# A change to a kernel

A Trainium2 kernel in raw Bass. Each change is traced through the code before it is run; then its result is given, and at the end why.

## The inputs

From the reference program:

~~~python
kernel_name = 'mk_adj_resnorm_d2_adj_r2_5b0937'
~~~

The reference program's inputs, by name, type and shape:

~~~text
x: float32 [16, 512, 128]
adj: float32 [512, 512]
L0_gnn_W1: float32 [256, 128]
L0_gnn_b1: float32 [256]
L0_gnn_g1: float32 [256]
L0_gnn_be1: float32 [256]
L0_gnn_W2: float32 [128, 256]
L0_gnn_b2: float32 [128]
L0_gnn_g2: float32 [128]
L0_gnn_be2: float32 [128]
L1_gnn_alpha_train: float32 [512]
L1_gnn_w: float32 [128, 128]
L1_gnn_d: float32 [128]
L1_gnn_fc_in_w: float32 [128, 128]
L1_gnn_fc_in_b: float32 [128]
~~~

## The kernel

This version passes the check below. Parts that the changes do not touch are left out, as marked.

~~~python
from contextlib import ExitStack
from math import comb
import concourse.bass as bass
from concourse import mybir
F32 = mybir.dt.float32
F32R = mybir.dt.float32r
ALU = mybir.AluOpType
ACT = mybir.ActivationFunctionType
AX = mybir.AxisListType
P = 128
EPS = 1e-5
STEPS = 8
DT = 1.0 / STEPS
def gnn_kernel(nc, x, adj, W1, b1, g1, be1, W2, b2, g2, be2, alpha, w, d, fin_w, fin_b, out):
    B, N, D = x.shape
    H = W1.shape[0]
    T = N // P
    FH = H // P
    GB = 4
    NG = B // GB
# ... lines 21 to 24 left out
    with ExitStack() as ctx:
# ... lines 26 to 34 left out
        zT = at("zT", 0, [P, FH, B, N])
        oT = zT[:, 0]
# ... lines 37 to 40 left out
        diag_t = at("diag_t", 56, [P, T, P])
        A_sum = at("A_sum", 54, [P, N])
        junk = at("junk", 44, [P, T, N])
        UT_hi = at("UT_hi", 32, [P, 2, 3, N], F32R)
        UT_lo = at("UT_lo", 44, [P, 2, 3, N], F32R)
        x1_hi = at("x1_hi", 56, [P, 2, N], F32R)
        x1_lo = at("x1_lo", 60, [P, 2, N], F32R)
        PT_hi = at("PT_hi", 64, [P, T, N], F32R)
        PT_lo = at("PT_lo", 72, [P, T, N], F32R)
        P2_hi = at("P2_hi", 80, [P, T, N], F32R)
        P2_lo = at("P2_lo", 88, [P, T, N], F32R)
        Ah_hi = at("Ah_hi", 96, [P, T, N], F32R)
        Ah_lo = at("Ah_lo", 104, [P, T, N], F32R)
        P3_hi = at("P3_hi", 96, [P, T, N], F32R)
        P3_lo = at("P3_lo", 104, [P, T, N], F32R)
        Pn_hi = at("Pn_hi", 112, [P, T, T, P], F32R)
        Pn_lo = at("Pn_lo", 120, [P, T, T, P], F32R)
        Z2_hi = at("Z2_hi", 112, [P, T, GB, D], F32R)
        Z2_lo = at("Z2_lo", 120, [P, T, GB, D], F32R)
        X_hi = at("X_hi", 128, [P, 2, N], F32R)
# ... lines 61 to 63 left out
        A_n = at("A_n", 144, [P, T, N])
        h_hi = at("h_hi", 128, [P, 2, FH, 2, N], F32R)
        h_lo = at("h_lo", 144, [P, 2, FH, 2, N], F32R)
        V_hi = at("V_hi", 128, [P, T, GB * D], F32R)
        V_lo = at("V_lo", 136, [P, T, GB * D], F32R)
        Z01 = at("Z01", 144, [P, T, GB, 2, D])
        Pn_32 = at("Pn_32", 152, [P, T, T, P])
        X = at("X", 160, [P, 4, N])
# ... lines 72 to 75 left out
        Z2 = at("Z2", 201, [P, T, D])
        V_32 = at("V_32", 168, [P, 2, GB * D])
        y_out = at("y_out", 172, [P, T, GB, D])
        G_hi = at("G_hi", 181.5, [P, 3, 3, D], F32R)
        G_lo = at("G_lo", 186, [P, 3, 3, D], F32R)
        ZB = at("ZB", 190.5, [P, T, 3 * D])
# ... lines 82 to 86 left out
        ident = at("ident", 200.5, [P, P])
# ... lines 88 to 93 left out
        vecT = at("vecT", 204, [P, 16])
        st1 = at("st1", 204.25, [P, FH, B, 6])
        st2 = at("st2", 205, [P, B, 6])
        c_row = at("c_row", 201, [P, N])
        ones_c = at("ones_c", 205.5, [P, 2])
# ... lines 99 to 101 left out
        c_hl = at("c_hl", 206.5, [P, T, 2], F32R)
# ... lines 103 to 105 left out
        B1, G1, BE1, B2, G2, BE2, DV, FB = 0, 2, 4, 6, 7, 8, 9, 10
# ... lines 107 to 111 left out
        mvx, sdx, rsx, nmx = small2[:, 0:8], small2[:, 8:12], small2[:, 12:16], small2[:, 16:20]
        c2, ms, sq_warm = small2[:, 20:24], small2[:, 24:28], small2[:, 28:29]
        mvy, sdy, rsy, nmy = ([small3[:, 20 * i + a:20 * i + z] for i in range(2)]
                              for a, z in ((0, 8), (8, 12), (12, 16), (16, 20)))
        wide = [ctx.enter_context(nc.psum_tensor(f"banks{2 * i}", [P, 2, 512], F32)) for i in range(4)]
        bank = [wide[i // 2][:, i % 2] for i in range(8)]
        def sem(name):
            return ctx.enter_context(nc.semaphore(name))
        adj_in, vec_in, w_in, w12_in, f_in, alpha_in = (sem(n) for n in (
            "adj_in", "vec_in", "w_in", "w12_in", "f_in", "alpha_in"))
        x_in = [sem(f"x_in{i}") for i in range(4)]
        out_sent = [sem(f"out_sent{t}") for t in range(T)]
        id_zero, id_ready, consts_ready = sem("id_zero"), sem("id_ready"), sem("consts_ready")
        vec_tr, w_tr, w12_tr, vec_ready, wT_ready, W_hi_ready, W_ready = (sem(n) for n in (
# ... lines 126 to 131 stand in the diff
        R_mm, R_ready = sem("R_mm"), sem("R_ready")
        X_hi_ready, X_split, agg_done, ag_hi_ready, agg_split = (sem(n) for n in (
            "X_hi_ready", "X_split", "agg_done", "ag_hi_ready", "agg_split"))
        z_done, z_stored, bn_link, bn_sq, bn_sd = (sem(n) for n in ("z_done", "z_stored", "bn_link", "bn_sq", "bn_sd"))
        bn1_ready, bn2_ready = sem("bn1_ready"), sem("bn2_ready")
        h_ready, h_hi_ready, h_hi_act, h_split, o_done, o_stored = (sem(n) for n in (
            "h_ready", "h_hi_ready", "h_hi_act", "h_split", "o_done", "o_stored"))
        PT_tr, PT_hi_ready, PT_ready = sem("PT_tr"), sem("PT_hi_ready"), sem("PT_ready")
        P2_mm, P2_hi_ready, P2_ready = sem("P2_mm"), sem("P2_hi_ready"), sem("P2_ready")
        P3_mm, P3_hi_ready, P3_ready = sem("P3_mm"), sem("P3_hi_ready"), sem("P3_ready")
        F_mm, F_evac = sem("F_mm"), sem("F_evac")
        G_hi_ready, G_ready = sem("G_hi_ready"), sem("G_ready")
        c_link, c2_mm, c2_row, c2_ready = sem("c_link"), sem("c2_mm"), sem("c2_row"), sem("c2_ready")
        zb_link, ZB_ready = sem("zb_link"), sem("ZB_ready")
# ... lines 146 to 154 stand in the diff
        HEAD = 4
# ... lines 156 to 161 stand in the diff
        def _(sp):
            sp.dma_start(al_in, alpha.rearrange("(p t) -> p t", t=T)).then_inc(alpha_in, 16)
            sp.dma_start(A_n[:], adj_v).then_inc(adj_in, 16)
# ... lines 165 to 177 left out
            with sp.Fori(1, B // 4) as i:
                for s in range(4):
                    sp.wait_ge(X_split, i * 4 + (s - 3))
                    sp.dma_start(X[:, s], x_v[i * 4 + s]).then_inc(x_in[s], 16)
# ... lines 182 to 197 stand in the diff
        def _(pool):
            pool.memset(ident[:], 0.0).then_inc(id_zero, 1)
            pool.memset(vec[:], 0.0).then_inc(id_zero, 1)
            pool.wait_ge(id_zero, 2)
            pool.affine_select(out=ident[:], in_=ident[:], compare_op=ALU.not_equal, fill=1.0, base=0,
                               pattern=[[-1, P]], channel_multiplier=1).then_inc(id_ready, 1)
            pool.memset(ones_c[:], 1.0)
# ... lines 205 to 210 stand in the diff
                                          c_n[:, t:t + 1], 1.0, ALU.mult, ALU.mult)
            last.then_inc(pool_link, 1)
            link += 1
# ... lines 214 to 258 left out
        def _(act):
            act.wait_ge(alpha_in, 16)
            act.activation(al, al_in, ACT.Sigmoid).then_inc(al_ready, 1)
            act.wait_ge(consts_ready, 1)
            act.activation(sq_warm, eps_t, ACT.Sqrt)
            act.wait_ge(adj_in, 16)
# ... lines 265 to 279 stand in the diff
            act.wait_ge(w12_tr, 1)
            act.activation(W1_hi[:], bank[5][:, 0:H], ACT.Copy)
            act.activation(W2_hi[:].rearrange("p f d -> p (f d)"), bank[5][:, H:2 * H], ACT.Copy).then_inc(W_hi_ready, 1)
            act.sem_inc(z_stored, 4)
            act.wait_ge(vec_ready, 1)
            def extra(key):
# ... lines 286 to 288 left out
                act.wait_ge(F_mm, j + 1)
                for m in range(3 * (j % 3), 3 * (j % 3) + 3):
                    k = STEPS - m
# ... lines 292 to 305 stand in the diff
                                   bias=vecT[:, B1 + f:B1 + f + 1]).then_inc(z_stored, 1)
                if head:
                    extra((b, "h"))
# ... lines 309 to 320 left out
            act.activation(v1e, mv1.rearrange("p (f two) -> p f two", two=2)[:, :, 1], ACT.Sqrt,
                           bias=eps_t).then_inc(bn_sd, 1)
            def relu(j, s):
                for f in (1, 0):
                    z = zT[:, f, bass.ds(j * 2, 2), :]
# ... lines 326 to 356 stand in the diff
            def affine(c, s):
                act.activation(y_T[:, s % 2], oT[:, c, :], ACT.Identity, bias=t2, scale=s2).then_inc(y_ready, 1)
            def root(c):
                act.wait_ge(x_mom, c + 1)
                act.activation(sdx, mvx.rearrange("p (t two) -> p t two", two=2)[:, :, 1], ACT.Sqrt,
                               bias=eps_t).then_inc(x_sd, 1)
            def normalize(c, s):
                act.wait_ge(x_norm, c + 1)
                for t in range(T):
                    part = X[:, s % 4, t * D:(t + 1) * D]
                    last = act.activation(part, part, ACT.Identity, bias=nmx[:, t:t + 1], scale=rsx[:, t:t + 1])
                last.then_inc(x1_ready, 1)
            def x1_high(c, s):
# ... lines 370 to 379 stand in the diff
                    root(c + 1)
                u_high(c, s, 1)
# ... lines 382 to 392 stand in the diff
                    act.activation(V_hi[:, t], V_32[:, t % 2], ACT.Copy).then_inc(V_hi_ready, 1)
            def out_root(g, t):
                act.wait_ge(y_mom, g * T + (t + 1))
                act.activation(sdy[t % 2], mvy[t % 2].rearrange("p (t two) -> p t two", two=2)[:, :, 1], ACT.Sqrt,
                               bias=eps_t).then_inc(y_sd, 1)
            def out_normalize(g, t):
                act.wait_ge(y_norm, g * T + (t + 1))
                for s in range(GB):
                    part = y_out[:, t, s]
# ... lines 402 to 418 stand in the diff
            stage_u(1, 1)
            with act.Fori(0, NG - 1) as g:
                for s in range(GB):
                    stage_z(g * GB + s, s)
                    stage_u(g * GB + (s + 2), s + 2)
# ... lines 424 to 454 stand in the diff
            dve.reciprocal(dinv, sd).then_inc(dinv_ready, 1)
            dve.wait_ge(dinv_ready, 1)
            for t in (0, 2):
                dve.tensor_scalar(A2[:, t], A_n[:, t].rearrange("p (q u) -> p u q", u=T), dinv[:, t:t + 1],
# ... lines 459 to 469 left out
            dve.wait_ge(wT_ready, 1)
            dve.tensor_scalar(wTd[:], wT[:], d_cl, None, ALU.mult).then_inc(wT_ready, 1)
# ... lines 472 to 477 stand in the diff
                                                in1=c_d[:, t:t + 1], op0=ALU.mult, op1=ALU.add)
            last.then_inc(c_link, 1)
            dve.wait_ge(c_link, 1)
            dve.tensor_copy(c_hl[:, :, 0], c1).then_inc(c_link, 1)
# ... lines 482 to 489 left out
            dve.tensor_tensor(W1_lo[:], bank[5][:, 0:H], W1_hi[:].bitcast(F32), ALU.subtract).then_inc(W_ready, 1)
            dve.tensor_tensor(W2_lo[:].rearrange("p f d -> p (f d)"), bank[5][:, H:2 * H],
                              W2_hi[:].rearrange("p f d -> p (f d)").bitcast(F32), ALU.subtract).then_inc(W_ready, 1)
            dve.wait_ge(R_mm, 1)
# ... lines 494 to 500 stand in the diff
                if kind == "R":
                    a, z, n = powers[j]
# ... lines 503 to 518 stand in the diff
                if not more:
                    last.then_inc(bn_link, 1)
                if head:
                    extra((b, "h"))
            for s in range(HEAD):
                layer1(s, s, head=True)
# ... lines 525 to 536 stand in the diff
                last = dve.bn_aggr(mv1[:, 2 * f:2 * f + 2], st1[:, f].rearrange("p b k -> p (b k)"))
            last.then_inc(bn_sq, 1)
            pt_low(T - 1)
# ... lines 540 to 544 left out
            dve.tensor_tensor(ms[:, 0:FH], mv1.rearrange("p (f two) -> p f two", two=2)[:, :, 0], s1,
                              ALU.mult).then_inc(bn_link, 1)
            dve.wait_ge(bn_link, 5)
            dve.tensor_tensor(t1, vecT[:, BE1:BE1 + FH], ms[:, 0:FH], ALU.subtract).then_inc(bn1_ready, 1)
# ... lines 549 to 590 stand in the diff
            dve.reciprocal(rstd2, v2e).then_inc(bn_link, 1)
            dve.wait_ge(bn_link, 7)
            dve.tensor_tensor(s2, rstd2, vecT[:, G2:G2 + 1], ALU.mult).then_inc(bn_link, 1)
            dve.wait_ge(bn_link, 8)
            dve.tensor_tensor(ms[:, 2:3], mv2[:, 0:1], s2, ALU.mult).then_inc(bn_link, 1)
            dve.wait_ge(bn_link, 9)
# ... lines 597 to 603 stand in the diff
            def moments(c, s, x_wait):
                dve.wait_ge(x_in[s % 4], x_wait)
                dve.wait_ge(y_tr, c + 1)
                dve.tensor_tensor(X[:, s % 4], X[:, s % 4], bank[0], ALU.add).then_inc(r_ready, 1)
# ... lines 608 to 616 left out
            def norm_scale(c):
                dve.wait_ge(x_sd, c + 1)
                dve.reciprocal(rsx, sdx).then_inc(x_rstd, 1)
                dve.wait_ge(x_rstd, c + 1)
                dve.scalar_tensor_tensor(out=nmx, in0=mvx.rearrange("p (t two) -> p t two", two=2)[:, :, 0],
                                         scalar=-1.0, in1=rsx, op0=ALU.mult, op1=ALU.mult).then_inc(x_norm, 1)
            def x1_low(c, s):
                dve.wait_ge(x1_hi_ready, c + 1)
# ... lines 625 to 659 stand in the diff
                dve.tensor_tensor(V_lo[:, t], V_32[:, t % 2], V_hi[:, t].bitcast(F32),
                                  ALU.subtract).then_inc(V_split, 1)
            def stage_v(g):
                for t in range(T):
                    if t >= 2:
                        dve.wait_ge(V_split, g * T + (t - 1))
                    dve.wait_ge(V_done, g * T + (t + 1))
                    dve.tensor_tensor(V_32[:, t % 2].rearrange("p (s d) -> p s d", d=D),
                                      bank[6 + t % 2].rearrange("p (s d) -> p s d", d=D), Z01[:, t, :, 1],
                                      ALU.add).then_inc(V_sum, 1)
                    if t:
                        v_low(g, t - 1)
                v_low(g, T - 1)
            def out_scale(g, t):
                dve.wait_ge(y_sd, g * T + (t + 1))
                dve.reciprocal(rsy[t % 2], sdy[t % 2]).then_inc(y_rstd, 1)
# ... lines 676 to 682 stand in the diff
                    dve.tensor_tensor(y_out[:, t], bank[6 + t % 2].rearrange("p (s d) -> p s d", d=D),
                                      Z01[:, t, :, 0], ALU.add).then_inc(q_ready, 1)
                    dve.wait_ge(q_ready, g * T + (t + 2))
                    for s in range(GB):
                        last = dve.bn_stats(st_y[:, s], y_out[:, t, s])
                    last.then_inc(ys_link, 1)
                    dve.wait_ge(ys_link, g * T + (t + 1))
                    dve.nop(nofuse=True)
# ... lines 691 to 705 stand in the diff
            with dve.Fori(0, NG - 1) as g:
                for s in range(GB):
                    stage_z(g * GB + s, s, (s > 0, s > 0))
                    stage_u(g * GB + (s + 2), s + 2, (g + (x2 + 1 + (s + 3) // 4)) * 16, carry=True)
                flush(g * GB + GB, GB)
                stage_v(g)
                stage_f(g)
            g = NG - 1
# ... lines 714 to 724 stand in the diff
                pe.matmul(dst, w_hi, m_hi, start=first, stop=False)
                pe.matmul(dst, w_hi, m_lo, start=False, stop=False)
                return pe.matmul(dst, w_lo, m_hi, start=False, stop=last)
# ... lines 728 to 769 left out
            def extra(key):
# ... lines 771 to 774 left out
                if kind == "R":
                    a, lhs, need = {2: (1, 1, 1), 3: (1, 2, 4), 5: (1, 4, 5)}[j]
# ... lines 777 to 804 left out
            for s in range(4):
# ... lines 806 to 818 left out
                elif s == 2:
                    pe.wait_ge(PT_ready, 1)
                    p_transposed(2)
            def power(dst, u, parts, src_hi, src_lo):
                for t in parts:
# ... lines 824 to 840 stand in the diff
                for e in range(2):
# ... lines 842 to 931 stand in the diff
                    stage_u(g * GB + (s + 2), s + 2)
                stage_v(g)
                stage_f(g)
            g = NG - 1
            for s in range(GB):
# ... lines 937 to 943 stand in the diff
def kernel(**inputs):
    import numpy as _np
# ... lines 946 to 958 left out
~~~

## The check

Each version is built for the chip and then run in the instruction-level simulator with its race detector on. The run must end, and the outputs must be finite and agree with the reference within bounds. A version can fail by a data race, a semaphore race, a deadlock, NaN or inf, wrong values, a read of memory that it has not written, or a refusal by the build. The simulator fills memory that was never written with NaN and refuses most reads of bytes that still belong to an earlier tile.

## Change 1, to the kernel above

~~~diff
--- before.py
+++ after.py
@@ -126,6 +126,7 @@
             "vec_tr", "w_tr", "w12_tr", "vec_ready", "wT_ready", "W_hi_ready", "W_ready"))
         A_sum_ready, cs_done, rs_ready, deg_link, deg_ready, sd_ready, dinv_ready = (sem(n) for n in (
             "A_sum_ready", "cs_done", "rs_ready", "deg_link", "deg_ready", "sd_ready", "dinv_ready"))
+        diag_ready = sem("diag_ready")
         A2_scaled, A2_ready, Ah_tr, Ah_hi_ready, Ah_ready = (sem(n) for n in (
             "A2_scaled", "A2_ready", "Ah_tr", "Ah_hi_ready", "Ah_ready"))
         al_ready, cn_ready, pool_link, Pn_ready = sem("al_ready"), sem("cn_ready"), sem("pool_link"), sem("Pn_ready")
@@ -146,9 +147,11 @@
         y_ready, y_tr, r_ready, xs_link, x_mom, x_sd, x_rstd, x_norm, x1_ready, x1_hi_ready, x1_split = (sem(n) for n in (
             "y_ready", "y_tr", "r_ready", "xs_link", "x_mom", "x_sd", "x_rstd", "x_norm", "x1_ready", "x1_hi_ready",
             "x1_split"))
+        x1_first = sem("x1_first")
         U_done, U_hi_ready, U_split = sem("U_done"), sem("U_hi_ready"), sem("U_split")
         Z_done, Z_stored, Z2_hi_ready, Z2_split = sem("Z_done"), sem("Z_stored"), sem("Z2_hi_ready"), sem("Z2_split")
         V_done, V_sum, V_hi_ready, V_split = sem("V_done"), sem("V_sum"), sem("V_hi_ready"), sem("V_split")
+        last_ready = sem("last_ready")
         F_done, q_ready, ys_link, y_mom, y_sd, y_rstd, y_norm, out_ready = (sem(n) for n in (
             "F_done", "q_ready", "ys_link", "y_mom", "y_sd", "y_rstd", "y_norm", "out_ready"))
         block = ctx.enter_context(nc.Block())
@@ -156,6 +159,9 @@
         PAIRS = B // 2
         EXTRA = {(0, "a"): ("R", 2), (0, "h"): ("R", 3), (1, "a"): ("R", 5), (1, "h"): ("F", 0), (2, "a"): ("F", 1),
                  (2, "h"): ("F", 2), (3, "a"): ("F", 3), (3, "h"): ("F", 4), (4, "h"): ("F", 5)}
+        U_bank = lambda j: bank[(0, 2, 3)[j]]
+        Z_bank = lambda t: bank[(4, 5, 1, 4)[t]]
+        P3_bank = lambda u: bank[(0, 2, 3, 6)[u]]
         PT_bank = lambda u: bank[7 - u % 2]
         extra_bank = lambda key: bank[6 + list(EXTRA).index(key) % 2]
         @block.sync
@@ -182,16 +188,19 @@
             for s in range(4):
                 sp.wait_ge(X_split, B - 3 + s)
                 sp.dma_start(X[:, s], x_v[s]).then_inc(x_in[s], 16)
-            def send(g):
-                for t in range(T):
-                    sp.wait_ge(out_ready, g * T + (t + 1))
+            def send(g, end=False):
+                for t in range(T):
+                    if end and t == T - 1:
+                        sp.wait_ge(last_ready, 1)
+                    else:
+                        sp.wait_ge(out_ready, g * T + (t + 1))
                     sp.dma_start(out_v[:, bass.ds(g * GB, GB), t, :], y_out[:, t]).then_inc(out_sent[t], 16)
             with sp.Fori(1, NG) as g:
                 for s in range(4):
                     sp.wait_ge(U_done, (g * 4 + (s - 3)) * 3)
                     sp.dma_start(X[:, s], x_v[g * 4 + s]).then_inc(x_in[s], 16)
                 send(g - 1)
-            send(NG - 1)
+            send(NG - 1, end=True)
             for t in range(T):
                 sp.wait_ge(out_sent[t], 16 * (NG + 1))
         @block.gpsimd
@@ -205,6 +214,11 @@
             pool.memset(eps_t, EPS).then_inc(consts_ready, 1)
             link = 0
             pool.wait_ge(adj_in, 16)
+            pool.wait_ge(id_ready, 1)
+            for t in range(T):
+                last = pool.tensor_tensor(diag_t[:, t], A_n[:, t].rearrange("p (q u) -> p u q", u=T)[:, t], ident[:],
+                                          ALU.mult)
+            last.then_inc(diag_ready, 1)
             pool.wait_ge(cn_ready, 2)
             for t in range(T):
                 last = pool.tensor_scalar(Pn_32[:, t], A_n[:, t].rearrange("p (q u) -> p u q", u=T),
@@ -265,15 +279,15 @@
             for t in range(T):
                 last = act.activation(junk[:, t], A_n[:, t], ACT.Copy, accum_out=rs[:, t:t + 1])
             last.then_inc(rs_ready, 1)
+            for b in range(2):
+                act.wait_ge(x_in[b], 16)
+                act.activation(X_hi[:, b], X[:, b], ACT.Copy).then_inc(X_hi_ready, 1)
             act.wait_ge(deg_ready, 1)
             act.activation(sd, deg, ACT.Sqrt).then_inc(sd_ready, 1)
             act.wait_ge(dinv_ready, 1)
             for t in (1, 3):
                 act.activation(A2[:, t], A_n[:, t].rearrange("p (q u) -> p u q", u=T), ACT.Copy,
                                scale=dinv[:, t:t + 1]).then_inc(A2_scaled, 1)
-            for b in range(2):
-                act.wait_ge(x_in[b], 16)
-                act.activation(X_hi[:, b], X[:, b], ACT.Copy).then_inc(X_hi_ready, 1)
             for t in range(T):
                 act.wait_ge(Ah_tr, t + 1)
                 act.activation(Ah_hi[:, t], bank[t], ACT.Copy, scale=dinv[:, t:t + 1]).then_inc(Ah_hi_ready, 1)
@@ -292,14 +306,19 @@
                     dst = G_32[:, k % 3, k // 3] if j < 3 else g_row[:, k % 3, (k // 3) * D:(k // 3 + 1) * D]
                     act.activation(dst, extra_bank(key)[:, (m % 3) * D:(m % 3 + 1) * D], ACT.Copy,
                                    scale=float(comb(STEPS, k))).then_inc(F_evac, 1)
-            def layer1(b, s, x_wait, more=True, head=False):
+            def agg_high(b, s):
                 act.wait_ge(agg_done, b + 1)
                 act.activation(ag_hi[:, s % 2], bank[s % 2], ACT.Copy).then_inc(ag_hi_ready, 1)
+            def layer1(b, s, x_wait, more=True, head=False):
+                if s != 3 or more:
+                    agg_high(b, s)
                 if more:
                     act.wait_ge(x_in[(s + 2) % 4], x_wait)
                     act.activation(X_hi[:, s % 2], X[:, (s + 2) % 4], ACT.Copy).then_inc(X_hi_ready, 1)
                 if head:
                     extra((b, "a"))
+                if s == 2 and not more:
+                    agg_high(B - 1, 3)
                 for f in range(FH):
                     act.wait_ge(z_done, b * FH + (f + 1))
                     act.activation(zT[:, f, b, :], bank[2 + FH * (s % 2) + f], ACT.Identity,
@@ -326,31 +345,40 @@
                     act.activation(z, z, ACT.Relu, bias=t1[:, f:f + 1], scale=s1[:, f:f + 1]).then_inc(h_ready, 1)
             def h_high(j, s):
                 act.wait_ge(h_ready, j * 2 + 1)
-                act.activation(h_hi[:, s, 1, 1], zT[:, 1, j * 2 + 1, :], ACT.Copy).then_inc(h_hi_act, 1)
+                act.nop(nofuse=True)
+                act.activation(h_hi[:, s, 1], zT[:, 1, bass.ds(j * 2, 2), :], ACT.Copy).then_inc(h_hi_act, 1)
             def store_o(j, s):
                 act.wait_ge(o_done, j + 1)
                 act.activation(oT[:, bass.ds(j * 2, 2), :], wide[2 + s][:], ACT.Identity,
                                bias=vecT[:, B2:B2 + 1]).then_inc(o_stored, 1)
             act.wait_ge(bn1_ready, 1)
             act.sem_inc(o_stored, 2)
+            def p2_high(t):
+                act.wait_ge(P2_mm, t + 1)
+                act.activation(P2_hi[:, t], bank[t], ACT.Copy).then_inc(P2_hi_ready, 1)
             for s in range(2):
                 relu(s, s)
                 h_high(s, s)
-            for t in range(T):
-                act.wait_ge(P2_mm, t + 1)
-                act.activation(P2_hi[:, t], bank[t], ACT.Copy).then_inc(P2_hi_ready, 1)
+                p2_high(s)
             def p3_high(t):
                 act.wait_ge(P3_mm, t + 1)
-                act.activation(P3_hi[:, t], bank[t], ACT.Copy).then_inc(P3_hi_ready, 1)
-            with act.Fori(0, PAIRS // 2 - 1) as i:
+                act.activation(P3_hi[:, t], P3_bank(t), ACT.Copy).then_inc(P3_hi_ready, 1)
+            def pairs(i, s):
+                relu(i * 2 + (s + 2), s)
+                store_o(i * 2 + s, s)
+                h_high(i * 2 + (s + 2), s)
+            for s in range(2):
+                pairs(0, s)
+                p2_high(s + 2)
+            with act.Fori(1, PAIRS // 2 - 1) as i:
                 for s in range(2):
-                    relu(i * 2 + (s + 2), s)
-                    store_o(i * 2 + s, s)
-                    h_high(i * 2 + (s + 2), s)
+                    pairs(i, s)
             store_o(PAIRS - 2, 0)
             p3_high(0)
-            p3_high(1)
-            store_o(PAIRS - 1, 1)
+            for e in range(2):
+                act.wait_ge(o_done, PAIRS + e)
+                act.activation(oT[:, B - 2 + e, :], wide[3][:, e], ACT.Identity,
+                               bias=vecT[:, B2:B2 + 1]).then_inc(o_stored, 1)
             act.wait_ge(bn_sq, 2)
             act.activation(v2e, mv2[:, 1:2], ACT.Sqrt, bias=eps_t).then_inc(bn_sd, 1)
             act.wait_ge(bn2_ready, 1)
@@ -370,10 +398,9 @@
                 act.wait_ge(x1_ready, c + 1)
                 act.activation(x1_hi[:, s % 2], X[:, s % 4], ACT.Copy).then_inc(x1_hi_ready, 1)
             def u_high(c, s, j):
-                act.wait_ge(U_done, c * 3 + (j + 1))
-                act.activation(UT_hi[:, s % 2, j], bank[1 + j], ACT.Copy).then_inc(U_hi_ready, 1)
+                act.wait_ge(U_done, c * 3 + (j + 2) % 3 + 1)
+                act.activation(UT_hi[:, s % 2, j], U_bank(j), ACT.Copy).then_inc(U_hi_ready, 1)
             def stage_u(c, s, nxt=True, nxt2=True):
-                u_high(c, s, 0)
                 if nxt2:
                     affine(c + 2, s)
                 if nxt:
@@ -382,11 +409,16 @@
                 if nxt:
                     normalize(c + 1, s + 1)
                 u_high(c, s, 2)
+                u_high(c, s, 0)
                 if nxt:
                     x1_high(c + 1, s + 1)
             def stage_z(c, s):
-                act.wait_ge(Z_stored, c * T + (T + 2))
+                act.wait_ge(Z_stored, c * T + (T + 4))
                 act.activation(Z2_hi[:, :, s % GB, :], Z2[:], ACT.Copy).then_inc(Z2_hi_ready, 1)
+            def stage_z_last():
+                for t in range(T):
+                    act.wait_ge(Z_stored, (B - 1) * T + (t + 5))
+                    act.activation(Z2_hi[:, t, GB - 1, :], Z2[:, t], ACT.Copy).then_inc(Z2_hi_ready, 1)
             def stage_v(g):
                 for t in range(T):
                     act.wait_ge(V_sum, g * T + (t + 1))
@@ -402,17 +434,22 @@
                     last = act.activation(part, part, ACT.Identity, bias=nmy[t % 2][:, s:s + 1],
                                           scale=rsy[t % 2][:, s:s + 1])
                 last.then_inc(out_ready, 1)
-            def stage_f(g):
-                for t in range(T):
+            def stage_f(g, end=False):
+                for t in range(T):
+                    if end and t == T - 1:
+                        out_normalize(g, t - 1)
                     out_root(g, t)
-                    if t:
+                    if t and not (end and t == T - 1):
                         out_normalize(g, t - 1)
-                out_normalize(g, T - 1)
+                if not end:
+                    out_normalize(g, T - 1)
             affine(0, 0)
             affine(1, 1)
+            p3_high(1)
+            root(0)
             p3_high(2)
-            root(0)
-            normalize(0, 0)
+            act.wait_ge(x1_first, 1)
+            act.sem_inc(x1_ready, 1)
             x1_high(0, 0)
             p3_high(3)
             stage_u(0, 0)
@@ -424,31 +461,27 @@
                 stage_v(g)
                 stage_f(g)
             g = NG - 1
-            for s in range(GB):
+            for s in range(GB - 1):
                 stage_z(g * GB + s, s)
                 if s < 2:
                     stage_u(g * GB + s + 2, s + 2, nxt=s < 1, nxt2=False)
+            stage_z_last()
             stage_v(g)
-            stage_f(g)
+            stage_f(g, end=True)
         @block.vector
         def _(dve):
             dve.wait_ge(adj_in, 16)
             dve.reduce_sum(A_sum[:], A_n[:].rearrange("p t m -> p m t"), AX.X).then_inc(A_sum_ready, 1)
-            dve.wait_ge(id_ready, 1)
-            for t in range(T):
-                last = dve.tensor_tensor(diag_t[:, t], A_n[:, t].rearrange("p (q u) -> p u q", u=T)[:, t], ident[:],
-                                         ALU.mult)
-            last.then_inc(deg_link, 1)
-            dve.wait_ge(deg_link, 1)
+            dve.wait_ge(diag_ready, 1)
             dve.reduce_sum(dg, diag_t[:], AX.X).then_inc(deg_link, 1)
             dve.wait_ge(rs_ready, 1)
-            dve.wait_ge(deg_link, 2)
+            dve.wait_ge(deg_link, 1)
             dve.tensor_tensor(cs, rs, dg, ALU.subtract).then_inc(deg_link, 1)
             dve.wait_ge(al_ready, 1)
             dve.tensor_scalar(c_n, al, DT * 0.5, None, ALU.mult).then_inc(cn_ready, 1)
             dve.tensor_scalar(c_d, al, -DT * 0.5, 1.0 - DT, ALU.mult, ALU.add).then_inc(cn_ready, 1)
             dve.wait_ge(cs_done, 1)
-            dve.wait_ge(deg_link, 3)
+            dve.wait_ge(deg_link, 2)
             dve.scalar_tensor_tensor(out=deg, in0=bank[4][:, 0:T], scalar=1.0, in1=cs, op0=ALU.add,
                                      op1=ALU.add).then_inc(deg_ready, 1)
             dve.wait_ge(sd_ready, 1)
@@ -472,6 +505,7 @@
             for b in range(2):
                 dve.wait_ge(X_hi_ready, b + 1)
                 dve.tensor_tensor(X_lo[:, b], X[:, b], X_hi[:, b].bitcast(F32), ALU.subtract).then_inc(X_split, 1)
+            dve.sem_inc(agg_split, 2)
             dve.wait_ge(cn_ready, 2)
             for t in range(T):
                 last = dve.scalar_tensor_tensor(out=c1[:, t:t + 1], in0=rs[:, t:t + 1], scalar=c_n[:, t:t + 1],
@@ -494,7 +528,6 @@
             dve.tensor_scalar(Rp[:, 1], bank[7][:, 0:D], DT, None, ALU.mult).then_inc(R_ready, 1)
             dve.tensor_scalar(Rp[:, 0], ident[:], 1.0, None, ALU.mult).then_inc(R_ready, 1)
             dve.tensor_scalar(b_bc[:], ident[:], 0.0, vecT[:, FB:FB + 1], ALU.mult, ALU.add).then_inc(R_ready, 1)
-            dve.sem_inc(agg_split, 2)
             powers = {2: (2, 3, 2), 3: (3, 5, 3), 5: (5, 9, 4)}
             def extra(key):
                 kind, j = EXTRA.get(key, ("", 0))
@@ -503,16 +536,26 @@
                     dve.wait_ge(R_mm, n)
                     dve.tensor_copy(Rp[:, a:z].rearrange("p m d -> p (m d)"),
                                     extra_bank(key)[:, 0:(z - a) * D]).then_inc(R_ready, 1)
-            def layer1(b, s, more=True, head=False):
+            def pt_low(t):
+                dve.wait_ge(PT_hi_ready, t + 1)
+                dve.tensor_tensor(PT_lo[:, t], PT_bank(t), PT_hi[:, t].bitcast(F32), ALU.subtract).then_inc(PT_ready, 1)
+            def agg_low(b, s):
                 dve.wait_ge(ag_hi_ready, b + 1)
                 dve.tensor_tensor(ag_lo[:, s % 2], bank[s % 2], ag_hi[:, s % 2].bitcast(F32),
                                   ALU.subtract).then_inc(agg_split, 1)
+            def layer1(b, s, more=True, head=False):
+                if s != 3 or more:
+                    agg_low(b, s)
                 if more:
                     dve.wait_ge(X_hi_ready, b + 3)
                     dve.tensor_tensor(X_lo[:, s % 2], X[:, (s + 2) % 4], X_hi[:, s % 2].bitcast(F32),
                                       ALU.subtract).then_inc(X_split, 1)
                 if head:
                     extra((b, "a"))
+                if s == 2 and not more:
+                    agg_low(B - 1, 3)
+                if not more:
+                    pt_low(s - 1)
                 for f in range(FH):
                     dve.wait_ge(z_stored, b * FH + (f + 1 + 4))
                     last = dve.bn_stats(st1[:, f, b, :], zT[:, f, b, :])
@@ -525,12 +568,9 @@
             with dve.Fori(1, B // 4 - 1) as i:
                 for s in range(4):
                     layer1(i * 4 + s, s)
-            def pt_low(t):
-                dve.wait_ge(PT_hi_ready, t + 1)
-                dve.tensor_tensor(PT_lo[:, t], PT_bank(t), PT_hi[:, t].bitcast(F32), ALU.subtract).then_inc(PT_ready, 1)
             for s in range(4):
-                if s:
-                    pt_low(s - 1)
+                if s == 1:
+                    pt_low(0)
                 layer1(B - 4 + s, s, more=s < 2)
             dve.wait_ge(bn_link, 2)
             for f in range(FH):
@@ -549,42 +589,46 @@
             def split_h(j, s, o_wait=None):
                 if o_wait is not None:
                     dve.wait_ge(o_done, o_wait)
-                dve.wait_ge(h_ready, j * 2 + 1)
-                dve.tensor_copy(h_hi[:, s, 1, 0], zT[:, 1, j * 2, :])
                 dve.wait_ge(h_ready, j * 2 + 2)
                 dve.tensor_copy(h_hi[:, s, 0], zT[:, 0, bass.ds(j * 2, 2), :]).then_inc(h_hi_ready, 1)
                 dve.wait_ge(h_hi_ready, j + 1)
-                dve.wait_ge(h_hi_act, j + 1)
                 for f in range(FH):
+                    if f == 1:
+                        dve.wait_ge(h_hi_act, j + 1)
                     last = dve.tensor_tensor(h_lo[:, s, f], zT[:, f, bass.ds(j * 2, 2), :],
                                              h_hi[:, s, f].bitcast(F32), ALU.subtract)
                 last.then_inc(h_split, 1)
-            def stats_o(j, s, end=False):
+            def stats_o(j, s):
                 dve.wait_ge(o_stored, j + 3)
                 for e in range(2):
-                    last = dve.bn_stats(st2[:, j * 2 + e, :], oT[:, j * 2 + e, :])
-                if end:
-                    last.then_inc(bn_link, 1)
-            split_h(0, 0)
-            dve.wait_ge(c2_mm, 1)
-            dve.tensor_copy(c_row[0:2], bank[6][0:2]).then_inc(c2_row, 1)
-            split_h(1, 1)
-            dve.wait_ge(c2_mm, 2)
-            dve.tensor_copy(c2, bank[7][:, 0:T]).then_inc(c2_ready, 1)
-            for t in range(T):
+                    dve.bn_stats(st2[:, j * 2 + e, :], oT[:, j * 2 + e, :])
+            def p2_low(t):
                 dve.wait_ge(P2_hi_ready, t + 1)
                 dve.tensor_tensor(P2_lo[:, t], bank[t], P2_hi[:, t].bitcast(F32), ALU.subtract).then_inc(P2_ready, 1)
+            for s in range(2):
+                split_h(s, s)
+                p2_low(s)
             def p3_low(t):
                 dve.wait_ge(P3_hi_ready, t + 1)
-                dve.tensor_tensor(P3_lo[:, t], bank[t], P3_hi[:, t].bitcast(F32), ALU.subtract).then_inc(P3_ready, 1)
-            with dve.Fori(0, PAIRS // 2 - 1) as i:
+                dve.tensor_tensor(P3_lo[:, t], P3_bank(t), P3_hi[:, t].bitcast(F32), ALU.subtract).then_inc(P3_ready, 1)
+            for s in range(2):
+                split_h(s + 2, s, s + 1)
+                stats_o(s, s)
+                p2_low(s + 2)
+            dve.wait_ge(c2_mm, 1)
+            dve.tensor_copy(c_row[0:2], bank[1][0:2]).then_inc(c2_row, 1)
+            with dve.Fori(1, PAIRS // 2 - 1) as i:
                 for s in range(2):
                     split_h(i * 2 + (s + 2), s, i * 2 + (s + 1))
                     stats_o(i * 2 + s, s)
+            dve.wait_ge(c2_mm, 2)
+            dve.tensor_copy(c2, bank[3][:, 0:T]).then_inc(c2_ready, 1)
             stats_o(PAIRS - 2, 0)
             p3_low(0)
-            p3_low(1)
-            stats_o(PAIRS - 1, 1, end=True)
+            for e in range(2):
+                dve.wait_ge(o_stored, PAIRS + 2 + e)
+                last = dve.bn_stats(st2[:, B - 2 + e, :], oT[:, B - 2 + e, :])
+            last.then_inc(bn_link, 1)
             dve.wait_ge(bn_link, 6)
             dve.bn_aggr(mv2, st2[:].rearrange("p b k -> p (b k)")).then_inc(bn_sq, 1)
             dve.wait_ge(bn_sd, 2)
@@ -597,7 +641,7 @@
             dve.tensor_tensor(t2, vecT[:, BE2:BE2 + 1], ms[:, 2:3], ALU.subtract).then_inc(bn2_ready, 1)
             dve.sem_inc(r_ready, 1)
             dve.sem_inc(U_split, 3)
-            dve.sem_inc(Z_stored, 2)
+            dve.sem_inc(Z_stored, 4)
             dve.sem_inc(q_ready, 1)
             for t in range(T):
                 dve.sem_inc(out_sent[t], 16)
@@ -625,35 +669,44 @@
                 dve.tensor_tensor(x1_lo[:, s % 2], X[:, s % 4], x1_hi[:, s % 2].bitcast(F32),
                                   ALU.subtract).then_inc(x1_split, 1)
             def u_low(c, s, j):
-                dve.wait_ge(U_hi_ready, c * 3 + (j + 1))
-                dve.tensor_tensor(UT_lo[:, s % 2, j], bank[1 + j], UT_hi[:, s % 2, j].bitcast(F32),
+                dve.wait_ge(U_hi_ready, c * 3 + (j + 2) % 3 + 1)
+                dve.tensor_tensor(UT_lo[:, s % 2, j], U_bank(j), UT_hi[:, s % 2, j].bitcast(F32),
                                   ALU.subtract).then_inc(U_split, 1)
             def stage_u(c, s, x_wait=None, carry=False):
-                u_low(c, s, 0)
                 if x_wait is not None:
                     moments(c + 1, s + 1, x_wait)
                     norm_scale(c + 1)
                 u_low(c, s, 1)
+                u_low(c, s, 2)
                 if not carry:
-                    u_low(c, s, 2)
+                    u_low(c, s, 0)
                     if x_wait is not None:
                         x1_low(c + 1, s + 1)
-            def stage_z(c, s, rest=(False, False)):
+            def z2_low_tile(t):
+                dve.wait_ge(Z2_hi_ready, B + t)
+                dve.tensor_tensor(Z2_lo[:, t, GB - 1, :], Z2[:, t], Z2_hi[:, t, GB - 1, :].bitcast(F32),
+                                  ALU.subtract).then_inc(Z2_split, 1)
+            def stage_z(c, s, rest=(False, False), end=False):
                 for t in range(T):
                     if t == 1 and rest[0]:
-                        u_low(c + 1, s + 1, 2)
+                        u_low(c + 1, s + 1, 0)
                     if t == 2 and rest[1]:
                         x1_low(c + 2, s + 2)
                     dve.wait_ge(Z_done, c * T + (t + 1))
-                    dve.tensor_tensor(Z01[:, t, s % GB].rearrange("p a d -> p (a d)"), bank[4 + t % 2][:, 0:2 * D],
+                    dve.tensor_tensor(Z01[:, t, s % GB].rearrange("p a d -> p (a d)"), Z_bank(t)[:, 0:2 * D],
                                       ZB[:, t, 0:2 * D], ALU.add)
-                    dve.tensor_tensor(Z2[:, t], bank[4 + t % 2][:, 2 * D:3 * D], ZB[:, t, 2 * D:3 * D],
+                    dve.tensor_tensor(Z2[:, t], Z_bank(t)[:, 2 * D:3 * D], ZB[:, t, 2 * D:3 * D],
                                       ALU.add).then_inc(Z_stored, 1)
+                    if end and t:
+                        z2_low_tile(t - 1)
+                if end:
+                    z2_low_tile(T - 1)
+                    return
                 dve.wait_ge(Z2_hi_ready, c + 1)
                 dve.tensor_tensor(Z2_lo[:, :, s % GB, :], Z2[:], Z2_hi[:, :, s % GB, :].bitcast(F32),
                                   ALU.subtract).then_inc(Z2_split, 1)
             def flush(c, s):
-                u_low(c + 1, s + 1, 2)
+                u_low(c + 1, s + 1, 0)
                 x1_low(c + 2, s + 2)
             def v_low(g, t):
                 dve.wait_ge(V_hi_ready, g * T + (t + 1))
@@ -676,7 +729,7 @@
                 dve.wait_ge(y_rstd, g * T + (t + 1))
                 dve.scalar_tensor_tensor(out=nmy[t % 2], in0=mvy[t % 2].rearrange("p (t two) -> p t two", two=2)[:, :, 0],
                                          scalar=-1.0, in1=rsy[t % 2], op0=ALU.mult, op1=ALU.mult).then_inc(y_norm, 1)
-            def stage_f(g):
+            def stage_f(g, end=False):
                 for t in range(T):
                     dve.wait_ge(F_done, g * T + (t + 1))
                     dve.wait_ge(out_sent[t], (g + 1) * 16)
@@ -691,15 +744,29 @@
                     for s in range(GB):
                         last = dve.bn_aggr(mvy[t % 2][:, 2 * s:2 * s + 2], st_y[:, s])
                     last.then_inc(y_mom, 1)
-                    if t:
+                    if t and not (end and t == T - 1):
                         out_scale(g, t - 1)
+                    if end and t == T - 2:
+                        out_scale(g, t)
                 out_scale(g, T - 1)
+                if end:
+                    dve.wait_ge(y_norm, NG * T)
+                    for s in range(GB):
+                        part = y_out[:, T - 1, s]
+                        last = dve.tensor_scalar(part, part, rsy[1][:, s:s + 1], nmy[1][:, s:s + 1], ALU.mult, ALU.add)
+                    last.then_inc(last_ready, 1)
             x2 = B // 4
             moments(0, 0, (x2 + 1) * 16)
+            p3_low(1)
+            norm_scale(0)
+            dve.wait_ge(x_norm, 1)
+            for t in range(T):
+                part = X[:, 0, t * D:(t + 1) * D]
+                last = dve.tensor_scalar(part, part, rsx[:, t:t + 1], nmx[:, t:t + 1], ALU.mult, ALU.add)
+            last.then_inc(x1_first, 1)
             p3_low(2)
-            norm_scale(0)
+            x1_low(0, 0)
             p3_low(3)
-            x1_low(0, 0)
             stage_u(0, 0, (x2 + 1) * 16)
             stage_u(1, 1, (x2 + 1) * 16)
             dve.wait_ge(ZB_ready, 1)
@@ -714,11 +781,11 @@
             for s in range(GB):
                 if s:
                     dve.wait_ge(Z2_split, g * GB + s)
-                stage_z(g * GB + s, s, (s in (1, 2), s == 1))
+                stage_z(g * GB + s, s, (s in (1, 2), s == 1), end=s == GB - 1)
                 if s < 2:
                     stage_u(g * GB + s + 2, s + 2, (x2 + NG) * 16 if s < 1 else None, carry=True)
             stage_v(g)
-            stage_f(g)
+            stage_f(g, end=True)
         @block.tensor
         def _(pe):
             def split_mm(dst, w_hi, w_lo, m_hi, m_lo, first, last):
@@ -824,17 +891,6 @@
                     last = split_mm(dst, Pn_hi[:, t, u], Pn_lo[:, t, u], src_hi[:, t], src_lo[:, t],
                                     t == 0, t == T - 1)
                 return last
-            pe.wait_ge(PT_ready, T)
-            pe.wait_ge(agg_split, B + 2)
-            for u in range(T):
-                if u == 2:
-                    pe.wait_ge(z_stored, FH * (B - 1) + 4)
-                power(bank[u], u, range(T), PT_hi, PT_lo).then_inc(P2_mm, 1)
-            pe.wait_ge(c_link, 3)
-            for t in range(T):
-                pe.matmul(bank[6][0:2], c_hl[:, t], PT_hi[:, t], start=t == 0, stop=False)
-                last = pe.matmul(bank[6][0:2], c_hl[:, t], PT_lo[:, t], start=False, stop=t == T - 1)
-            last.then_inc(c2_mm, 1)
             def project(j, s):
                 pe.wait_ge(h_split, j + 1)
                 pe.wait_ge(o_stored, j + 1)
@@ -842,90 +898,115 @@
                     for f in range(FH):
                         last = split_mm(wide[2 + s][:, e], W2_hi[:, f], W2_lo[:, f], h_hi[:, s, f, e],
                                         h_lo[:, s, f, e], f == 0, f == FH - 1)
+                    if j == PAIRS - 1 and e == 0:
+                        last.then_inc(o_done, 1)
                 last.then_inc(o_done, 1)
+            def p_square(u):
+                for t in range(T):
+                    if u == 0:
+                        pe.wait_ge(PT_ready, t + 1)
+                    last = power(bank[u], u, (t,), PT_hi, PT_lo)
+                last.then_inc(P2_mm, 1)
+            pe.wait_ge(agg_split, B + 2)
+            p_square(0)
+            p_square(1)
+            pe.wait_ge(z_stored, FH * (B - 1) + 4)
+            p_square(2)
             pe.wait_ge(z_stored, FH * B + 4)
             for j in range(PAIRS):
-                if j == 1:
-                    pe.wait_ge(c2_ready, 1)
                 project(j, j % 2)
                 if j == 0:
+                    p_square(3)
+                elif j == 1:
+                    pe.wait_ge(P2_ready, 2)
+                    pe.wait_ge(c_link, 3)
+                    for t in range(T):
+                        pe.matmul(bank[1][0:2], c_hl[:, t], PT_hi[:, t], start=t == 0, stop=False)
+                        last = pe.matmul(bank[1][0:2], c_hl[:, t], PT_lo[:, t], start=False, stop=t == T - 1)
+                    last.then_inc(c2_mm, 1)
+                elif j == 2:
+                    pe.wait_ge(P2_ready, T)
                     pe.wait_ge(c2_row, 1)
                     for u in range(T):
-                        last = pe.matmul(bank[7][:, u:u + 1], c_row[0:2, u * P:(u + 1) * P], ones_c[0:2, 0:1],
+                        last = pe.matmul(bank[3][:, u:u + 1], c_row[0:2, u * P:(u + 1) * P], ones_c[0:2, 0:1],
                                          start=True, stop=True)
                     last.then_inc(c2_mm, 1)
-                if 2 <= j < 6:
-                    pe.wait_ge(P2_ready, T)
-                    u, half = (j - 2) // 2, j % 2
-                    last = power(bank[u], u, (2 * half, 2 * half + 1), P2_hi, P2_lo)
+                elif j == 3 or j == 4:
+                    half = j - 3
+                    last = power(P3_bank(0), 0, (2 * half, 2 * half + 1), P2_hi, P2_lo)
                     if half:
                         last.then_inc(P3_mm, 1)
-            power(bank[2], 2, range(T), P2_hi, P2_lo).then_inc(P3_mm, 1)
+            pe.wait_ge(c2_ready, 1)
+            power(P3_bank(1), 1, range(T), P2_hi, P2_lo).then_inc(P3_mm, 1)
+            power(P3_bank(2), 2, range(0, 2), P2_hi, P2_lo)
             def y_nodes(c, s):
                 pe.wait_ge(y_ready, c + 1)
-                pe.wait_ge(r_ready, c + 1)
+                pe.wait_ge(U_split, c * 3)
                 for t in range(T):
                     last = pe.transpose(bank[0][:, t * P:(t + 1) * P], y_T[:, s % 2, t * P:(t + 1) * P], ident[:])
                 last.then_inc(y_tr, 1)
-            def powers_of_x(c, s):
-                pe.wait_ge(x1_ready, c + 1)
-                pe.wait_ge(U_split, c * 3 + 1)
-                for t in range(T):
-                    last = pe.transpose(bank[1][:, t * P:(t + 1) * P], X[:, s % 4, t * D:(t + 1) * D], ident[:])
-                last.then_inc(U_done, 1)
+            def powers_of_x(c, s, nxt):
                 pe.wait_ge(x1_split, c + 1)
                 for j, (m_hi, m_lo) in enumerate(((PT_hi, PT_lo), (P2_hi, P2_lo))):
-                    pe.wait_ge(U_split, c * 3 + (j + 2))
+                    pe.wait_ge(U_split, c * 3 + (j + 1))
                     for t in range(T):
                         k = slice(t * D, (t + 1) * D)
                         last = split_mm(bank[2 + j], x1_hi[:, s % 2, k], x1_lo[:, s % 2, k], m_hi[:, t],
                                         m_lo[:, t], t == 0, t == T - 1)
                     last.then_inc(U_done, 1)
+                pe.wait_ge(r_ready, c + (2 if nxt else 1))
+                for t in range(T):
+                    last = pe.transpose(bank[0][:, t * P:(t + 1) * P], X[:, s % 4, t * D:(t + 1) * D], ident[:])
+                last.then_inc(U_done, 1)
             def stage_u(c, s, nxt=True):
                 if nxt:
                     y_nodes(c + 1, s + 1)
-                powers_of_x(c, s)
+                powers_of_x(c, s, nxt)
             def stage_z(c, s):
                 pe.wait_ge(U_split, c * 3 + 6)
                 for t in range(T):
-                    pe.wait_ge(Z_stored, c * T + (t + 1))
+                    pe.wait_ge(Z_stored, c * T + (4, 2, 3, 5)[t])
                     k = slice(t * P, (t + 1) * P)
                     for j in range(3):
-                        last = split_mm(bank[4 + t % 2][:, 0:3 * D], UT_hi[:, s % 2, j, k], UT_lo[:, s % 2, j, k],
+                        last = split_mm(Z_bank(t)[:, 0:3 * D], UT_hi[:, s % 2, j, k], UT_lo[:, s % 2, j, k],
                                         G_hi[:, j].rearrange("p a d -> p (a d)"),
                                         G_lo[:, j].rearrange("p a d -> p (a d)"), j == 0, j == 2)
                     last.then_inc(Z_done, 1)
-            def times_p3(hi, lo, t, part_ready, need, done):
-                for u in range(T):
+            def times_p3(hi, lo, t, parts, part_ready, need, done):
+                for u in parts:
                     pe.wait_ge(part_ready, need(u))
                     k = slice(t * P, (t + 1) * P)
                     last = split_mm(bank[6 + t % 2], P3_hi[:, u, k], P3_lo[:, u, k], hi(u), lo(u), u == 0, u == T - 1)
-                last.then_inc(done, 1)
-            def stage_v(g):
-                for t in range(T):
+                if T - 1 in parts:
+                    last.then_inc(done, 1)
+            P3_STEPS = ((0, (0, 1, 2)), (1, (0, 1, 2)), (0, (3,)), (1, (3,)), (2, range(T)), (3, range(T)))
+            def stage_v(g, end=False):
+                for t, parts in P3_STEPS:
                     if t >= 2:
                         pe.wait_ge(V_sum, g * T + (t - 1))
                     else:
                         pe.wait_ge(q_ready, g * T + 1)
                     times_p3(lambda u: Z2_hi[:, u].rearrange("p s d -> p (s d)"),
-                             lambda u: Z2_lo[:, u].rearrange("p s d -> p (s d)"), t, Z2_split,
-                             lambda u: g * GB + GB, V_done)
+                             lambda u: Z2_lo[:, u].rearrange("p s d -> p (s d)"), t, parts, Z2_split,
+                             lambda u: g * GB + (GB + (u if end else 0)), V_done)
             def stage_f(g):
-                for t in range(T):
+                for t, parts in P3_STEPS:
                     if t >= 2:
                         pe.wait_ge(q_ready, g * T + t)
                     else:
                         pe.wait_ge(V_sum, g * T + (t + 3))
-                    times_p3(lambda u: V_hi[:, u], lambda u: V_lo[:, u], t, V_split, lambda u: g * T + (u + 1), F_done)
+                    times_p3(lambda u: V_hi[:, u], lambda u: V_lo[:, u], t, parts, V_split,
+                             lambda u: g * T + (u + 1), F_done)
             pe.wait_ge(bn2_ready, 1)
-            pe.wait_ge(P3_ready, 2)
+            pe.wait_ge(P3_ready, 1)
             y_nodes(0, 0)
-            power(bank[3], 3, range(T), P2_hi, P2_lo).then_inc(P3_mm, 1)
-            pe.wait_ge(P3_ready, T)
+            power(P3_bank(2), 2, range(2, T), P2_hi, P2_lo).then_inc(P3_mm, 1)
+            power(P3_bank(3), 3, range(T), P2_hi, P2_lo).then_inc(P3_mm, 1)
+            pe.wait_ge(P3_ready, 3)
             pe.wait_ge(G_ready, 1)
             stage_u(0, 0)
             stage_u(1, 1)
-            pe.wait_ge(ZB_ready, 1)
+            pe.wait_ge(P3_ready, T)
             with pe.Fori(0, NG - 1) as g:
                 for s in range(GB):
                     stage_z(g * GB + s, s)
@@ -937,7 +1018,7 @@
                 stage_z(g * GB + s, s)
                 if s < 2:
                     stage_u(g * GB + s + 2, s + 2, nxt=s < 1)
-            stage_v(g)
+            stage_v(g, end=True)
             stage_f(g)
 _ORDER = ["x", "adj", "L0_gnn_W1", "L0_gnn_b1", "L0_gnn_g1", "L0_gnn_be1", "L0_gnn_W2", "L0_gnn_b2", "L0_gnn_g2",
           "L0_gnn_be2", "L1_gnn_alpha_train", "L1_gnn_w", "L1_gnn_d", "L1_gnn_fc_in_w", "L1_gnn_fc_in_b"]
~~~

### Trace

1. Hunks in diff order.
- Semaphores `diag_ready`, `x1_first`, `last_ready`; bank maps `U_bank`=(0,2,3), `Z_bank`=(4,5,1,4), `P3_bank`=(0,2,3,6).
- sp `send` waits `last_ready` for the last tile.
- Pool builds `diag_t`; DVE's build is removed and `deg_link` counts drop by one.
- ACT: two `X_hi` copies hoisted; `agg_high(B-1,3)` hoisted; `h_high` covers the whole f=1 half; P2/P3 evacuations interleaved; last pair stored per `e`; U order 1,2,0; Z2_hi per tile at the end; last output tile left to DVE.
- DVE: matching changes; `agg_split` seed moved up; c2 reads move to banks 1 and 3; `Z_stored` seeded with 4; first x1 normalized by DVE.
- PE: `p_square`, c2 matmuls in banks 1 and 3, P3 pieces, `y_nodes` waits `U_split`, `powers_of_x` transposes last into bank 0, `stage_z` thresholds, `P3_STEPS`.

2. Does `diag_t` have its inputs? Pool waits `adj_in` 16 and `id_ready` 1, then increments `diag_ready` on the last of four. Both inputs and the output are SBUF. DVE waits `diag_ready` 1; its reduce brings `deg_link` to 1, the subtract to 2, and the waits are 1 and 2. The counts agree. Each Q7 core reads its own partitions, apart from `ident`, which is behind a semaphore.

3. Hoisted X_hi: bytes 128 to 132 KiB, two slots, with `x_in[b]` waited. A_n starts at 144 and junk ends at 52. No printed tensor live then overlaps it.

4. `agg_high(B-1,3)` in step s=2: the older reader of ag_hi slot 1 is z(B-3), whose `z_done` ACT met in step s=1. DVE follows `ag_hi_ready`. Whether PE issues agg(B-1) early enough lies in left-out lines, so liveness there cannot be established either way.

5. P2 phase. `p_square(0)` waits `PT_ready` up to 4, after `agg_split` B+2, so banks 0 and 1 are free. `p_square(2)` waits `z_stored` FH*(B-1)+4, which with the seed 4 covers z(B-2) in banks 2 and 3. `p_square(3)` to bank 3 comes later still. The c2 row in bank 1 waits `P2_ready` 2; the c2 columns in bank 3 wait `P2_ready` T and `c2_row`. DVE's order split_h(0), p2_low(0), split_h(1), p2_low(1), split_h(2) on o_done 1, and so on to p2_low(3) needs only projects 0 and 1. PE after project 2 waits T, which is therefore reachable.

6. Does ACT's wider h_hi write hit a live slot? `h_high(j+2)` follows `store_o(j)`, which waited o_done j+1, so project j has finished with that slot. DVE writes h_lo for f=1 behind `h_hi_act` j+1, and `h_split` follows.

7. Last pair: project(PAIRS-1) increments `o_done` to PAIRS after e=0 and PAIRS+1 after e=1. ACT waits PAIRS+e. `o_stored`: seed 2 plus PAIRS-1 stores is PAIRS+1, then PAIRS+2 and PAIRS+3; DVE waits PAIRS+2+e. ACT reads bank 6 while PE writes bank 7, different banks. `bn_link` still reaches 6.

8. P3: u=0 in bank 0 at j=3,4; u=1 in bank 2; u=2 in bank 3 after `c2_ready`, left open over `y_nodes(0)`. The transposes touch bank 0 only, and `P3_ready` 1 frees that bank. The Trainium skill's PSUM page confines the bit clearing to the written bank, so bank 3's partial sum survives.

9. Z counts with seed 4: t=0 reuses bank 4 from t=3 of c-1, count 4c+4; t=1 needs 4c+2; t=2 needs 4c+3; t=3 needs t=0 of c, 4c+5. The code has (4,2,3,5). ACT's c*T+T+4 and the final (B-1)*T+t+5 agree.

10. U counts: the order is 1,2,0 with `U_split` seed 3. Bank 2 reuse for c needs 3c+1, and bank 3 needs 3c+2; both are waited. `y_nodes(c+1)` waits 3c+3, which is all three parts of c-1, so U0(c-1) has left bank 0.

11. Now bank 0 holds y(c+1) when `powers_of_x(c)` writes U0 there. Its guard is `pe.wait_ge(r_ready, c + (2 if nxt else 1))`. What does that count mean? DVE keeps `dve.sem_inc(r_ready, 1)`, and `moments` does `X += bank[0]` with `.then_inc(r_ready, 1)`. Values: seed 1, moments(0) gives 2, moments(1) gives 3, in general moments(c) gives c+2. The old `y_nodes(c)` wait at c+1 confirms this: it released after moments(c-1).

12. Run c=0, nxt true. PE `y_nodes(1)` transposes into bank 0 and raises `y_tr` to 2. DVE `moments(1)` waits `y_tr` 2 and reads bank 0. PE then waits `x1_split` 1, `U_split` 1 and 2, writes banks 2 and 3, waits `r_ready` 2, and transposes X(0) into bank 0. `r_ready` 2 was reached by moments(0); reading y(1) raises it to 3.

13. Could another wait order it? `x1_split` 1 comes from `x1_low(0,0)`, before DVE's `stage_u(0)`, where moments(1) stands. `U_split` 1 and 2 are inside the seed 3. `P3_ready` 3 and `G_ready` precede `y_nodes(1)`. None comes after moments(1)'s read.

14. Middle trip c=5: bank 0 holds y(6); the guard is 7, reached by moments(5). `x1_split` 6 is after moments(5), not moments(6). `U_split` 16 and 17 concern c=4, whose U parts 1 and 2 follow moments(5). The same hole recurs on every nxt trip. With nxt false, guard c+1 is weak but `x1_split` c+1 already implies moments(c).

15. The 24 or more matmuls between y and the transposes give DVE time, so values may come out right, but no semaphore orders the read and the write. The Trainium skill's PSUM page also makes a TensorE write against a VectorE read of one bank and quadrant a collision. It is an unordered pair.

16. The rest: DVE's first normalize waits `x_norm` 1 and raises `x1_first`, and ACT waits for that and passes it on through `x1_ready`. The final tile waits `y_norm` NG*T, and sp takes `last_ready`. P3_STEPS interleaves banks 6 and 7, each its own group. None adds a fault.

17. Weighing: step 12 leaves DVE's read of bank 0 and PE's overwrite unordered on every schedule, from the first x stage on. The hidden PE lines in step 4 are only an open question. The forecast is that the race detector reports a data race on bank 0.

Verdict before the run: it fails with a data race (chance of passing: 7 in 100).

### Result

The version failed with a data race.

~~~text
PsumBankConflict: PSUM bank conflict (core 0): PE WRITE(banks0) and the earlier DVE READ(banks0) both use PSUM bank 0, partitions 0-31, and nothing orders them: the earlier instruction is DVE instruction #181 and engine PE is only synchronized with DVE instructions through #179.
Prior Instruction I-1765 : DVE TensorTensor wait:S[y_tr]>=2 out=[dt.float32@X_84_set+512:[[2048, 128], [1, 512]]] in=[dt.float32@X_84_set+512:[[2048, 128], [1, 512]], dt.float32@banks0_set:[[1024, 128], [1, 512]]] op=AluOpType.add  update:S[r_ready]++1
Current Instruction I-2996 :  PE Matmult wait:S[r_ready]>=2 out=[dt.float32@banks0_set:[[1024, 128], [1, 128]]] in=[dt.float32@ident_100_set:[[128, 128], [1, 128]], dt.float32@X_84_set:[[2048, 128], [1, 128]]] start_tensor_calc=True stop_tensor_calc=True is_transpose=True tile_size=(128, 128) tile_position=(0, 0) 
~~~

## Trying a fix

Steps 11 to 13 found this: DVE #181, waiting y_tr>=2, is moments(1) reading bank 0; the PE transpose of X(0) waits only r_ready>=2, which moments(0) supplies. The guard needs c + 3 with nxt, and c + 2 names moments(c) without it.

~~~diff
--- before.py
+++ after.py
@@ -955,5 +955,5 @@
                                         m_lo[:, t], t == 0, t == T - 1)
                     last.then_inc(U_done, 1)
-                pe.wait_ge(r_ready, c + (2 if nxt else 1))
+                pe.wait_ge(r_ready, c + (3 if nxt else 2))
                 for t in range(T):
                     last = pe.transpose(bank[0][:, t * P:(t + 1) * P], X[:, s % 4, t * D:(t + 1) * D], ident[:])
~~~

With the seed of 1, moments(c+1) brings r_ready to c + 3, so its read precedes the overwrite. No cycle appears: y_nodes(c+1) is issued earlier, and DVE runs those moments before any part of U(c). The last chunk needs B + 1, exactly the final count. The X load it needs waits for chunk c - 3, already finished. Remaining risk is a second fault in left-out lines, such as the agg order or the ZB work. Chance of passing: 84 in 100.

The patched version passed the check.

The pass confirms that the raised count orders each read of y in bank 0 before the U0 transposes, and the check finds no second fault; the patched version was not run on a chip. It cures the fault. It removes the overlap that is the fault itself: the transposes of X(c) may no longer run beside the add of moments(c+1). Without nxt, `x1_split` already implied moments(c), so c + 2 adds no order there. The change's other hunks were not tested alone.

## Why change 1 failed

The rule is that a new TensorE write to a bank must be ordered after the other engine's last read of that bank in the same 32-partition quadrants, whatever the columns; it comes from the message and the PSUM page. Before the change, U0 was transposed into bank 1, only y used bank 0 at this stage, and `y_nodes` waited `r_ready` c+1, the read of the previous y. A chip is exposed too: by that page an overlap in time raises an error with wrong reads, and an early write would replace y. Whether they meet in time is not run.

The trace in hindsight. Steps 11 and 12 decided it, and they hold; step 13 rightly excluded the other waits. Step 2 makes an exception of `ident` that is not needed, since each Q7 core reads its own partitions of `ident` too. Step 4 rested on left-out PE lines; the pass of the patched version, with those lines unchanged, settles that agg(B-1) is issued in time. Step 15's remark on timing was not run.

To carry over. When a PSUM bank is given a second tenant, work out from the semaphore's seed which read each wait value really stands for, and check that the new write is ordered, by that wait or another, after the last read of the previous tenant.
